# A change to a kernel

A Trainium2 kernel in raw Bass. Each change is traced through the code before it is run; then its result is given, and at the end why.

## The inputs

From the reference program:

~~~python
kernel_name = 'mk_xattn_ffn_d4_seqx_r4_a17d77'
~~~

The reference program's inputs, by name, type and shape:

~~~text
x: float32 [8, 256, 256]
ctx_1024: float32 [8, 77, 256]
fside_SxS2_0: float32 [256, 77]
L0_xattn_Wq: float32 [16, 256, 16]
L0_xattn_bq: float32 [16, 16]
L0_xattn_Wk: float32 [16, 256, 16]
L0_xattn_bk: float32 [16, 16]
L0_xattn_Wv: float32 [16, 256, 16]
L0_xattn_bv: float32 [16, 16]
L0_xattn_Wo: float32 [256, 256]
L0_xattn_bo: float32 [256]
L0_ffn_w1: float32 [1024, 256]
L0_ffn_conv_w: float32 [1024, 1, 3]
L0_ffn_conv_b: float32 [1024]
L0_ffn_w2: float32 [256, 1024]
L1_xattn_Wq: float32 [256, 256]
L1_xattn_Wk: float32 [256, 256]
L1_xattn_Wv: float32 [256, 256]
L1_xattn_Wp: float32 [256, 256]
L1_xattn_bp: float32 [256]
L1_xattn_ln_g: float32 [16]
L1_xattn_ln_b: float32 [16]
L1_ffn_in_proj_w: float32 [768, 256]
L1_ffn_in_proj_b: float32 [768]
L1_ffn_out_w: float32 [256, 256]
L1_ffn_out_b: float32 [256]
L1_ffn_gate_w: float32 [8, 256]
L1_ffn_gate_b: float32 [8]
L1_ffn_w1: float32 [8, 1024, 256]
L1_ffn_b1: float32 [8, 1024]
L1_ffn_w2: float32 [8, 256, 1024]
L1_ffn_b2: float32 [8, 256]
L1_ffn_ln1_g: float32 [256]
L1_ffn_ln1_b: float32 [256]
L1_ffn_ln2_g: float32 [256]
L1_ffn_ln2_b: float32 [256]
L2_xattn_Wq: float32 [256, 256]
L2_xattn_Wkv: float32 [256, 512]
L2_xattn_Wo: float32 [256, 256]
L2_xattn_rel_bias: float32 [32, 16]
L2_ffn_signatures_raw: float32 [64, 256]
L2_ffn_knot_values: float32 [8]
L2_ffn_temperature: float32 [1]
L2_ffn_compress_w1: float32 [256, 64]
L2_ffn_compress_b1: float32 [64]
L2_ffn_compress_w2: float32 [64, 2]
L2_ffn_compress_b2: float32 [2]
L2_ffn_spline_w1: float32 [64, 2, 16]
L2_ffn_spline_b1: float32 [64, 16]
L2_ffn_spline_w2: float32 [64, 16, 1]
L2_ffn_spline_b2: float32 [64, 1]
L2_ffn_directions: float32 [64, 256]
L2_ffn_norm_gamma: float32 [256]
L2_ffn_norm_beta: float32 [256]
L2_ffn_output_scale: float32 [1]
L3_ffn_weight: float32 [256, 256]
~~~

## The kernel

This version passes the check below. Parts that the changes do not touch are left out, as marked.

~~~python
from contextlib import ExitStack
import numpy as np
import concourse.bass as bass
from concourse import mybir
F32 = mybir.dt.float32
BF16 = mybir.dt.bfloat16
U32 = mybir.dt.uint32
ALU = mybir.AluOpType
ACT = mybir.ActivationFunctionType
AX = mybir.AxisListType
P = 128
B = 8
S = 256
T = S // P
NT = B * T
D = 256
C = D // P
S2 = 77
H = 16
# ... lines 20 to 22 left out
FF = 1024
FC = FF // P
E = 8
G = 128
NTILES = 64
NCL = 8
TPC = NTILES // NCL
GRID = 16
COMP = 64
KNOTS = 8
BUCKETS = 32
NREL = S + S2 - 1
TABLE = 3 * GRID + GRID + 1 + D
# ... lines 36 to 42 stand in the diff
    out = (rel > 0).astype(np.int32) * half
    rel = np.abs(rel)
    far = np.log(np.maximum(rel, 1).astype(np.float32) / np.float32(exact)) / np.float32(np.log(128 / exact))
    far = exact + (far * np.float32(half - exact)).astype(np.int32)
    return out + np.where(rel < exact, rel, np.minimum(far, half - 1))
PACK0 = dict(ident=P, ones=P, blk=HC, iota=NTILES,
# ... lines 49 to 51 left out
PACK1 = dict(before=P, in_w=C * 3 * D, in_b=3 * D, out_w=C * D, out_b=D, gate_w=C * E, gate_b=E, eb1=E * FC, eb2=D,
# ... lines 53 to 69 left out
    def inc(self, ins):
        ins.then_inc(self.sem, 1)
        self.n += 1
        if self.reg is None:
            self.base += 1
            self.n = 0
    def sync(self):
        value = self.base + self.n
        if self.reg is not None:
            value = self.reg * self.per + value
        self.eng.wait_ge(self.sem, value)
    def link(self, ins):
        self.inc(ins)
        self.sync()
def program(nc, pack0, pack1, pack2, x_in, ctx_in, ctxT_in, w1T_in, w2T_in, ew1_in, ew2_in, out):
    with ExitStack() as ctx:
        def sb(name, shape, dt=F32):
            return ctx.enter_context(nc.sbuf_tensor(name, shape, dt))
        def sem(name):
            return ctx.enter_context(nc.semaphore(name))
        def sems(stage, *names):
            return {"stage": stage, **{n: sem(f"{stage}_{n}") for n in names}}
        X = sb("X", [P, NT, D])
# ... lines 93 to 95 left out
        W1 = sb("W1", [P, N1])
        BIAS2 = sb("BIAS2", [P, T, H, S2])
        big = sb("big", [P, 4 * NT * D])
        scr = sb("scr", [P, 12288])
        identb = sb("identb", [P, P], BF16)
        neghalf = sb("neghalf", [P, NT * H])
        PS = ctx.enter_context(nc.psum_tensor("PS", [P, 8, 512], F32))
        assert N2 + KEEP0 <= N0, (N2 + KEEP0, N0)
        w = {}
        for tensor, pack, at in ((W0, PACK0, 0), (W1, PACK1, 0), (W0, PACK2, KEEP0)):
# ... lines 106 to 108 left out
        ident, ones, blk, iota = w["ident"], w["ones"], w["blk"], w["iota"]
        def kc(name, n):
            return w[name].rearrange("p (c n) -> p c n", c=C)
        def bank(b, n=512, at=0, parts=P):
            return PS[0:parts, b, at:at + n]
        class Cut:
            def __init__(self, tensor, at=0, end=None):
                self.t, self.at, self.end = tensor, at, end
            def __call__(self, n, parts=P, dt=F32):
                words = n if dt != BF16 else n // 2
                v = self.t[0:parts, self.at:self.at + words]
                self.at += words
                assert self.end is None or self.at <= self.end, (self.at, self.end)
                assert self.at <= self.t.shape[1], self.at
                return v.bitcast(BF16) if dt == BF16 else v
# ... lines 124 to 133 left out
        dve_chain = sem("dve_chain")
        consts_ready = sem("consts_ready")
        out_stored = sem("out_stored")
        def stage_end(eng, name):
            eng.drain().then_inc(stage_done, 1)
            eng.wait_ge(stage_done, 4 * stage_number[name])
        var_ready, rstd_ready, z_ready = (sem(n) for n in ("var_ready", "rstd_ready", "z_ready"))
        def nth(s, i):
            return i + B * NORMS.index(s["stage"])
        def ln_dve(ch, v, i, s, z, src=None):
# ... lines 144 to 172 left out
        CHUNKS = [min(P * c, HS - P) for c in range(NCH)]
# ... lines 174 to 177 left out
        for c in range(NCH):
            at, done = CHUNKS[c], (CHUNKS[c - 1] + P if c else 0)
# ... lines 180 to 186 left out
        F_END = 3 * C * FF + FC * (S + 2) + FC * 3 * P
# ... lines 188 to 199 left out
        F_END = C * FF + FC * D + (C * FF + FC * D) // 2 + FC * (S + 2) + FC * 3 * P
# ... lines 201 to 210 left out
        cut = Cut(big, C * FF + FC * D, F_END)
# ... lines 212 to 231 left out
        at_ = sems("att", "w_centered", "k_psum", "v_psum", "v_kept", "vb_zero", "vb_done", "ring_full", "ring_free",
                   "var_ready", "rstd_ready", "z_ready", "s_full", "s_free", "max_ready", "sub_ready", "p_ready",
                   "o_full", "on_ready", "ot_full", "ot_ready", "y_full", "y_done",
                   "ksq_ready", "kvar_ready", "kr_ready", "kn_ready", "kb_ready", "qsq_ready", "qvar_ready", "qr_ready", "qn_ready", "xb_ready", "vb_done_too")
        AHEAD = {0: 2, 1: 3, 2: 2}
        KR_EARLY = 4
        def extras(lay, u):
# ... lines 239 to 245 stand in the diff
            return first + ([("q", j)] if j < B else [])
        def ring_order(lay):
            if lay == 1:
                yield from (("z", 0), ("q", 0), ("z", 1), ("q", 1), ("kt", 0), ("qt", 0), ("z", 2), ("q", 2), ("kt", 1), ("qt", 1))
            else:
                yield from (("z", 0), ("q", 0), ("z", 1), ("q", 1))
            for u in range(NT):
# ... lines 253 to 258 stand in the diff
                ring[(lay_,) + key_] = len(ring)
        def ring_bank(lay, *key):
            return 4 + ring[(lay,) + key] % 2
        def PTILE(lay, u):
            return NT * lay + u
# ... lines 264 to 274 left out
        def att_dve(v, ch, lay):
            s = at_
            def stats_of(j):
                b = j % 2
                if j >= 2:
                    v.wait_ge(s["z_ready"], SAMPLE(lay, j) - 1)
                for t in range(T):
                    ch.inc(v.bn_stats(a_stats[b][:, t, :], X[:, T * j + t, :]))
                ch.sync()
                for t in range(T):
                    ch.inc(v.bn_aggr(a_mv[b][:, t, :], a_stats[b][:, t, :]))
                ch.sync()
                v.tensor_scalar(a_ve[b], a_mv[b][:, :, 1], EPS, None, ALU.add).then_inc(s["var_ready"], 1)
            def z_of(j):
                b = j % 2
                if j >= 2:
                    v.wait_ge(s["ring_full"], ring[(lay, "z", j - 2)] + 1)
                v.wait_ge(s["rstd_ready"], SAMPLE(lay, j) + 1)
# ... lines 293 to 296 left out
            def scores(u):
                t = u % T
                sc, mx = a_sc[lay][u % 3], a_mx[u % 3]
                v.wait_ge(s["s_full"], PTILE(lay, u) + 1)
                if u >= 3:
                    v.wait_ge(s["ring_full"], ring[(lay, "p", u - 3, 2)] + 1)
# ... lines 303 to 319 left out
            def normed(u):
                o3 = bank(6 + u % 2, H * (DH + 1)).rearrange("p (h d) -> p h d", h=H)
                v.wait_ge(s["o_full"], PTILE(lay, u) + 1)
                if u:
                    v.wait_ge(s["on_ready"], PTILE(lay, u))
# ... lines 325 to 327 left out
            def residual(u):
                if lay != 2:
# ... lines 330 to 335 stand in the diff
                    w3 = w[name].rearrange("p (g d) -> p g d", d=DH)
                    ch.link(v.tensor_reduce(wsum, w3, AX.X, ALU.add))
                    ch.link(v.tensor_scalar(wsum, wsum, 1.0 / DH, None, ALU.mult))
                    v.tensor_tensor(w3, w3, wsum.unsqueeze(2).broadcast_to([P, C * H, DH]), ALU.subtract).then_inc(s["w_centered"], 1)
# ... lines 340 to 343 left out
            def query_vars(j):
                v.wait_ge(s["qsq_ready"], j + 1)
                ch.link(v.tensor_reduce(a_qvar[j % 2], a_qsq.rearrange("p (g d) -> p g d", d=DH), AX.X, ALU.add))
                v.tensor_scalar(a_qvar[j % 2], a_qvar[j % 2], 1.0 / DH, EPS, ALU.mult, ALU.add).then_inc(s["qvar_ready"], 1)
# ... lines 348 to 392 left out
            for u in range(NT + 1):
                i, odd = divmod(u, 2)
# ... lines 395 to 407 left out
                if j < B:
                    if odd:
# ... lines 410 to 415 stand in the diff
            ch.link(v.tensor_reduce(a_kvar[:, n * 2 * H:(n + 1) * 2 * H],
                                    a_ksq[:, n * 2 * D:(n + 1) * 2 * D].rearrange("p (g d) -> p g d", d=DH), AX.X, ALU.add))
            v.tensor_scalar(a_kvar[:, n * 2 * H:(n + 1) * 2 * H], a_kvar[:, n * 2 * H:(n + 1) * 2 * H], 1.0 / DH, EPS,
# ... lines 419 to 421 left out
        def vb_zeroed(g, lay):
            g.memset(a_VB[lay].rearrange("p c k b d -> p (c k b d)"), 0.0).then_inc(at_["vb_zero"], 1)
        def v_ones(g, lay):
            g.memset(a_V[lay][:, :, :, DH:DH + 1].rearrange("p h b d -> p (h b) d"), 1.0).then_inc(at_["vb_zero"], 1)
        def key_rstd(g, j):
            g.wait_ge(at_["kvar_ready"], j // 2 + 1)
            g.tensor_tensor(a_kr[:, j * H:(j + 1) * H], a_kvar[:, j * H:(j + 1) * H], neghalf[0:S2, 0:H],
                            ALU.pow).then_inc(at_["kr_ready"], 1)
        def att_pool(g, lay):
# ... lines 431 to 434 left out
            def biased(j):
                bias = w["bo0" if lay == 0 else "bp1"].unsqueeze(1).broadcast_to([P, T, D])
                g.wait_ge(s["z_ready"], SAMPLE(lay, j) + 1)
                xs = X[:, T * j:T * j + T, :]
                g.tensor_tensor(xs, xs, bias, ALU.add).then_inc(s["xb_ready"], 1)
# ... lines 440 to 445 stand in the diff
            def subtracted(u):
                sc3 = a_sc[lay][u % 3].rearrange("p (h s) -> p h s", h=H)
                g.wait_ge(s["max_ready"], S_FREE(lay, u))
                g.tensor_tensor(sc3, sc3, a_mx[u % 3].unsqueeze(2).broadcast_to([P, H, S2]),
                                ALU.subtract).then_inc(s["sub_ready"], 1)
# ... lines 451 to 467 left out
            for u in range(NT):
                i, odd = divmod(u, 2)
                if lay != 1 and u + 2 < NT:
                    subtracted(u + 2)
                if lay == 1 and not odd and i + 2 < B:
                    if i + 2 >= KR_EARLY:
                        key_rstd(g, i + 2)
                    query_rstd(i + 2)
                if lay != 2 and not odd and i + 1 < B:
# ... lines 477 to 482 stand in the diff
            a.activation(a_V[lay][:, :, 2 * n:2 * n + 2, 0:DH].rearrange("p h b d -> p b h d"),
                         bank(b, parts=S2).rearrange("p (b h d) -> p b h d", b=2, h=H),
                         ACT.Copy).then_inc(s["v_kept"], 1)
        def rows_kept(a, n, b):
            s = at_
            a.wait_ge(s["k_psum"], 4 + n + 1)
            a.activation(a_k1[:, n * 2 * D:(n + 1) * 2 * D], bank(b, parts=S2), ACT.Copy)
            a.activation(a_ksq[:, n * 2 * D:(n + 1) * 2 * D], bank(b, parts=S2), ACT.Square).then_inc(s["ksq_ready"], 1)
        def att_act(a, lay):
            s = at_
            scale = {0: DH ** -0.5, 1: 1.0, 2: 1.0}[lay]
            def taken(*key):
                a.wait_ge(s["ring_full"], ring[(lay,) + key] + 1)
            def extra(kind, j):
                taken(kind, j)
# ... lines 498 to 503 stand in the diff
                            ins = a.activation(a_KB[lay][:, m, w2, j, :], bank(b, S2, m * S2), ACT.Identity,
                                               bias=a_bpar[:, w2:w2 + 1], scale=a_gpar[:, w2:w2 + 1])
                    ins.then_inc(s["ring_free"], 1)
                elif kind == "qt":
                    a.activation(a_QT[j % 2], bank(b).rearrange("p (c n) -> p c n", c=C), ACT.Identity,
                                 bias=a_gq[:, 1:2], scale=a_gq[:, 0:1]).then_inc(s["ring_free"], 1)
                elif lay == 1:
                    if j:
                        a.wait_ge(s["qvar_ready"], j)
                    a.activation(a_qsq, bank(b), ACT.Square).then_inc(s["qsq_ready"], 1)
                    a.activation(a_q1[j % 2], bank(b), ACT.Copy).then_inc(s["ring_free"], 1)
                elif lay == 0:
                    for m in range(C):
                        ins = a.activation(a_QT[j % 2][:, m, :], bank(b, S, m * S), ACT.Identity, bias=w["bq0"][:, m:m + 1])
                    ins.then_inc(s["ring_free"], 1)
                else:
                    a.activation(a_QT[j % 2], bank(b).rearrange("p (c n) -> p c n", c=C), ACT.Copy).then_inc(s["ring_free"], 1)
            def exps(u):
                a.wait_ge(s["sub_ready"], PTILE(lay, u) + 1)
                a.activation(a_sc[lay][u % 3], a_sc[lay][u % 3], ACT.Exp, scale=scale).then_inc(s["p_ready"], 1)
            def probs(u, g):
                taken("p", u, g)
                n = 4 if g < 2 else 2
                a.activation(a_PT[u % 2][:, 4 * g:4 * g + n, :], bank(ring_bank(lay, "p", u, g), n * P).rearrange("p (c n) -> p c n", c=n),
                             ACT.Copy).then_inc(s["ring_free"], 1)
            def outs(u):
                a.wait_ge(s["ot_full"], PTILE(lay, u) + 1)
                a.activation(a_OT, bank(6 + u % 2, D).rearrange("p (c n) -> p c n", c=C), ACT.Copy).then_inc(s["ot_ready"], 1)
# ... lines 532 to 538 left out
            if lay == 0:
                a.wait_ge(s["v_psum"], 6)
                a.activation(w["bo0"], bank(7, D), ACT.Copy)
                a.activation(w["bp1"], bank(7, D, D), ACT.Copy).then_inc(s["w_centered"], 1)
# ... lines 543 to 549 left out
            for u in range(NT + 1):
# ... lines 551 to 557 left out
                if u + 1 < NT:
                    exps(u + 1)
# ... lines 560 to 565 stand in the diff
                    ins = pe.matmul(bank(b, D, r * D, S2), CTXT[:, k, 2 * n + r, :], wt[:, k, :], start=(k == 0), stop=(k == C - 1))
            return ins
        def keys_made(pe, lay, n, b):
            wk = kc(f"wk{lay}", D)
# ... lines 570 to 577 left out
            ins.then_inc(at_["k_psum"], 1)
        def values_made(pe, lay, n, b):
            by_position(pe, kc(f"wv{lay}", D), b, n).then_inc(at_["v_psum"], 1)
        def att_pe(pe, lay):
# ... lines 582 to 598 left out
            def take(*key):
                n = ring[(lay,) + key]
                if n >= 2:
                    pe.wait_ge(s["ring_free"], n - 1)
                return 4 + n % 2
            def extra(kind, j):
                b = take(kind, j)
                if kind == "z":
                    pe.wait_ge(s["z_ready"], SAMPLE(lay, j) + 1)
# ... lines 608 to 613 stand in the diff
                        ins = pe.transpose(bank(b, S2, m * S2), a_k1[:, j * D + m * P:j * D + (m + 1) * P], ident[0:S2, 0:S2])
                elif kind == "qt":
                    pe.wait_ge(s["qn_ready"], j + 1)
                    for t in range(T):
                        for m in range(C):
                            at = t * D + m * P
                            ins = pe.transpose(bank(b, P, m * S + t * P), a_q1[j % 2][:, at:at + P], ident)
                else:
                    pe.wait_ge(s["ring_free"], ring[(lay, "z", j)] + 1)
                    for r in range(2):
                        for k in range(C):
                            if lay == 1:
                                ins = pe.matmul(bank(b, D, r * D), a_zT[lay][j % 2][:, k, r * P:(r + 1) * P], wq[:, k, :],
                                                start=(k == 0), stop=(k == C - 1))
                            else:
                                ins = pe.matmul(bank(b, S, r * S), wq[:, k, r * P:(r + 1) * P], a_zT[lay][j % 2][:, k, :],
                                                start=(k == 0), stop=(k == C - 1))
                ins.then_inc(s["ring_full"], 1)
            def scores(u):
                i, t = divmod(u, T)
                if t == 0:
                    pe.wait_ge(s["ring_free"], ring[(lay, "qt" if lay == 1 else "q", i)] + 1)
                if u == 0 and lay != 1:
                    pe.wait_ge(s["kb_ready"], 4 * (lay // 2) + 4)
                if lay == 1:
                    if u:
                        pe.wait_ge(s["sub_ready"], PTILE(lay, u))
# ... lines 641 to 648 left out
            def probs(u, g):
                b = take("p", u, g)
                if g == 0:
                    pe.wait_ge(s["p_ready"], PTILE(lay, u) + 1)
                for k in range(4 if g < 2 else 2):
                    at = CHUNKS[4 * g + k]
# ... lines 655 to 672 left out
            def turned(u):
                pe.wait_ge(s["on_ready"], PTILE(lay, u) + 1)
# ... lines 675 to 677 left out
            def projected(u):
                pe.wait_ge(s["ot_ready"], PTILE(lay, u) + 1)
# ... lines 680 to 706 left out
            for u in range(NT + 1):
# ... lines 708 to 717 left out
                    outputs(u, 1)
                if u >= 1:
# ... lines 720 to 725 stand in the diff
        f_w1 = cut(C * FF)
        f_w2 = cut(FC * D)
# ... lines 728 to 731 left out
        cut = Cut(scr)
# ... lines 733 to 755 left out
        ffn0 = sems("ffn0", "wsum_ready", "wsum_psum", "taps_ready", "w_ready", "wide1_ready", "zT_psum", "zT_ready", "h_psum", "g_ready", "y_psum", "silu_ready", "amax_ready", "amaxT_psum",
# ... lines 757 to 762 left out
        def ffn0_dve(v, ch):
            s = ffn0
            def stats_of(i):
                b = i % 2
                for t in range(T):
                    ch.inc(v.bn_stats(f_stats[b][:, t, :], X[:, T * i + t, :]))
                ch.sync()
                for t in range(T):
                    ch.inc(v.bn_aggr(f_mv[b][:, t, :], f_stats[b][:, t, :]))
                ch.sync()
                v.tensor_scalar(f_ve[b], f_mv[b][:, :, 1], EPS, None, ALU.add).then_inc(var_ready, 1)
# ... lines 774 to 892 left out
        def ffn0_act(a):
# ... lines 894 to 906 left out
            def silus(i, p):
# ... lines 908 to 910 left out
                for f in (2 * p, 2 * p + 1):
                    ins = a.activation(f_y[i % 2][:, f, :], bank(2 + p % 2, S, (f % 2) * S), ACT.Silu,
                                       bias=w["conv_b"][:, f:f + 1])
# ... lines 914 to 1024 left out
        cut = Cut(big)
# ... lines 1026 to 1029 left out
        cut = Cut(scr, FF * C + FC * D)
# ... lines 1031 to 1036 left out
        cut = Cut(scr)
# ... lines 1038 to 1073 left out
        cut = Cut(scr, 8192)
# ... lines 1075 to 1084 left out
        qkv = sems("qkv", "var_ready", "rstd_ready", "z_ready", "zT_psum", "zT_ready", "qkv_psum", "q_evac", "v_evac", "z_kept", "bias_psum", "bias_ready")
        samp = sems("samp", "row8_ready", "eb2_psum", "eb2_kept", "v_loaded", "prod_ready", "b_dve", "b_pe", "sub_ready", "exp_ready",
                    "vprod_ready", "d_psum", "cT_ready", "y_full", "y_taken", "var_ready", "rstd_ready", "x1_ready", "xT_psum", "xT_ready",
                    "top_ready", "texp_ready", "sel_ready", "slot_ready")
        rows_zeroed, rows_scattered = sem("rows_zeroed"), sem("rows_scattered")
        moe = sems("moe", "xT_psum", "xT_ready", "h_psum", "h_act", "h_dve", "y_psum", "y_dve", "y_sent")
# ... lines 1091 to 1093 left out
        norm2 = sems("norm2")
# ... lines 1095 to 1114 left out
            v.tensor_scalar(q_rstd, q_mv[:, :, 1], EPS, None, ALU.add).then_inc(s["var_ready"], 1)
# ... lines 1116 to 1136 left out
            g.sem_inc(s["z_kept"], 2)
            g.wait_ge(s["var_ready"], 1)
            g.tensor_tensor(q_rstd, q_rstd, neghalf[:, 0:NT], ALU.pow).then_inc(s["rstd_ready"], 1)
# ... lines 1140 to 1147 left out
            a.sem_inc(s["zT_ready"], 2)
# ... lines 1149 to 1161 left out
        def qkv_pe(pe):
            s = qkv
            in_w = kc("in_w", 3 * D)
# ... lines 1165 to 1169 left out
            pe.sem_inc(s["zT_psum"], 2)
# ... lines 1171 to 1225 left out
        def bias_products(pe, n, b):
            t, k0, kn = BIAS_PARTS[n]
            for k in range(k0, k0 + kn, 4):
                at = t * P + (S2 - 1) - k
# ... lines 1230 to 1272 left out
                v.tensor_scalar(s_ve[u % 2], s_mv[u % 2][:, 1:2], EPS, None, ALU.add).then_inc(s["var_ready"], 1)
# ... lines 1274 to 1404 left out
                g.tensor_tensor(s_rstd[u % 2], s_ve[u % 2], neghalf[:, 0:1], ALU.pow).then_inc(s["rstd_ready"], 1)
# ... lines 1406 to 1461 left out
        def samp_pe(pe):
            s = samp
            out_w, gate_w = kc("out_w", D), kc("gate_w", E)
# ... lines 1465 to 1651 left out
        def norm2_dve(v, ch):
# ... lines 1653 to 1669 left out
            def added(i):
                y = n_y[i % 2]
                v.wait_ge(rstd_ready, nth(s, i) + 1)
# ... lines 1673 to 1687 left out
        def norm2_pool(g):
            s = norm2
            def rstd_of(i):
                g.wait_ge(var_ready, nth(s, i) + 1)
                g.tensor_tensor(n_rstd[i % 2], n_ve[i % 2], neghalf[:, 0:T], ALU.pow).then_inc(rstd_ready, 1)
# ... lines 1693 to 1698 left out
        def norm2_act(a):
            values_kept(a, 2, 0, 6)
            values_kept(a, 2, 1, 7)
            for n in range(4):
                m, half = n // 2, n % 2
                a.wait_ge(at_["k_psum"], 8 + n + 1)
# ... lines 1705 to 1707 left out
                ins.then_inc(at_["kb_ready"], 1)
# ... lines 1709 to 1712 left out
        def norm2_pe(pe):
# ... lines 1714 to 1717 left out
                keys_made(pe, 2, n, n)
            for n in range(2, 4):
                pe.wait_ge(at_["v_kept"], 8 + n - 1)
                values_made(pe, 2, n, 6 + n % 2)
            pe.wait_ge(rows_zeroed, 16 * 9)
            for n in range(len(BIAS_PARTS)):
                if BIAS_BANKS[n] == 0:
# ... lines 1725 to 1732 stand in the diff
        r_pick = cut(NT * NTILES)
        r_comp = cut(NT * 2).rearrange("p (n j) -> p n j", n=NT)
# ... lines 1735 to 1757 stand in the diff
            ch.inc(v.tensor_scalar(r_q, raw, 0.3, None, ALU.is_gt))
# ... lines 1759 to 1839 stand in the diff
            ch.link(v.reciprocal(r_temp, r_temp))
            ch.link(v.tensor_tensor(r_dk[:, 0:KNOTS - 1], w["knots"][:, 1:KNOTS], w["knots"][:, 0:KNOTS - 1], ALU.subtract))
            io = iota[:, 0:NCL].unsqueeze(1).broadcast_to([P, NT, NCL])
# ... lines 1843 to 1849 stand in the diff
                ch.link(v.reciprocal(g_v, g_v))
                ch.link(v.tensor_scalar(g_v, g_v, float(KNOTS - 1), None, ALU.mult))
                ch.link(v.tensor_scalar(g_low, g_v, ROUND, ROUND, ALU.add, ALU.subtract))
                ch.link(v.tensor_tensor(g_val, g_low, g_v, ALU.is_gt))
                ch.link(v.tensor_tensor(g_low, g_low, g_val, ALU.subtract))
                ch.link(v.tensor_scalar(g_low, g_low, float(KNOTS - 2), None, ALU.min))
                ch.link(v.tensor_tensor(g_in, steps, g_low.unsqueeze(2).broadcast_to(segment), ALU.is_equal))
                ch.inc(v.tensor_tensor(g_at, g_in, w["knots"][:, 0:KNOTS - 1].unsqueeze(1).broadcast_to(segment), ALU.mult))
                ch.link(v.tensor_tensor(g_in, g_in, r_dk[:, 0:KNOTS - 1].unsqueeze(1).broadcast_to(segment), ALU.mult))
                ch.inc(v.tensor_reduce(g_val, g_at, AX.X, ALU.add))
                ch.inc(v.tensor_tensor(g_v, g_v, g_low, ALU.subtract))
                ch.link(v.tensor_reduce(g_dif, g_in, AX.X, ALU.add))
                ch.link(v.tensor_tensor(g_v, g_v, g_dif, ALU.mult))
                ch.link(v.tensor_tensor(g_val, g_val, g_v, ALU.add))
                return g_val.rearrange("p (n c) -> p n c", n=NT)
            def first_max(src, onehot):
                ch.link(v.tensor_reduce(r_m, src, AX.X, ALU.max))
                ch.link(v.tensor_tensor(r_eq, src, r_m.unsqueeze(2).broadcast_to([P, NT, NCL]), ALU.is_equal))
                ch.link(v.tensor_scalar(r_eq, r_eq, -float(NCL), float(NCL), ALU.mult, ALU.add))
# ... lines 1869 to 1883 stand in the diff
        def gates_pool(g):
# ... lines 1885 to 1895 stand in the diff
        b_y = cut(T * D).rearrange("p (t d) -> p t d", t=T)
        b_xb = [cut(T * D).rearrange("p (t d) -> p t d", t=T) for _ in range(2)]
        b_ohT = cut(P)
        b_ln = {}
        for kind in "scf":
# ... lines 1901 to 1922 left out
        tail = sems("tail", "var_ready", "rstd_ready", "cz_ready",
# ... lines 1924 to 1945 left out
        def tail_dve(v, ch):
            s = tail
            w3 = kc("w3", D)
            def stats_of(kind, i, src):
                stats, mv_, ve_, rstd_ = b_ln[kind]
                for t in range(T):
                    ch.inc(v.bn_stats(stats[:, t, :], src(t)))
                ch.sync()
                for t in range(T):
                    ch.inc(v.bn_aggr(mv_[:, t, :], stats[:, t, :]))
                ch.sync()
                v.tensor_scalar(ve_, mv_[:, :, 1], EPS, None, ALU.add).then_inc(s["var_ready"], 1)
# ... lines 1958 to 2049 left out
                g.tensor_tensor(rstd_, ve_, neghalf[:, 0:T], ALU.pow).then_inc(s["rstd_ready"], 1)
# ... lines 2051 to 2092 left out
        def tail_pe(pe):
# ... lines 2094 to 2096 left out
            def turn(kind, i):
# ... lines 2098 to 2174 left out
        def out_sp(sp):
            for i in range(B):
                sp.wait_ge(tail["x_ready"], i + 1)
# ... lines 2178 to 2182 left out
        def _(sp):
# ... lines 2184 to 2190 left out
            sp.dma_start(W1[:, :], pack1).then_inc(in_w2, 16)
# ... lines 2192 to 2205 left out
        def _(g):
            g.memset(neghalf[:, :], -0.5).then_inc(consts_ready, 1)
# ... lines 2208 to 2216 left out
            stage_end(g, "qkv")
            samp_pool(g)
            stage_end(g, "samp")
            moe_pool(g)
            stage_end(g, "moe")
            norm2_pool(g)
# ... lines 2223 to 2230 stand in the diff
        @block.scalar
        def _(a):
# ... lines 2233 to 2235 left out
            stage_end(a, "att0")
# ... lines 2237 to 2241 left out
            stage_end(a, "qkv")
            samp_act(a)
            stage_end(a, "samp")
            moe_act(a)
            stage_end(a, "moe")
            norm2_act(a)
# ... lines 2248 to 2255 stand in the diff
        @block.tensor
        def _(pe):
# ... lines 2258 to 2260 left out
            stage_end(pe, "att0")
            ffn0_pe(pe)
            stage_end(pe, "ffn0")
            att_pe(pe, 1)
            stage_end(pe, "att1")
            qkv_pe(pe)
            stage_end(pe, "qkv")
            samp_pe(pe)
# ... lines 2269 to 2280 stand in the diff
        @block.vector
        def _(v):
# ... lines 2283 to 2285 left out
            ch.inc(v.tensor_copy(identb[:, :], ident))
# ... lines 2287 to 2289 left out
            stage_end(v, "ffn0")
            att_dve(v, ch, 1)
            stage_end(v, "att1")
            qkv_dve(v, ch)
            stage_end(v, "qkv")
            samp_dve(v, ch)
# ... lines 2296 to 2307 stand in the diff
def _rows(a):
    return a.reshape(-1, P, a.shape[1]).transpose(1, 0, 2).reshape(P, -1)
# ... lines 2310 to 2328 left out
def kernel(**inputs):
# ... lines 2330 to 2335 left out
    parts0 = dict(
        ident=np.eye(P, dtype=np.float32), ones=np.ones((P, P), np.float32),
# ... lines 2338 to 2347 left out
    parts1 = dict(
        before=np.triu(np.ones((P, P), np.float32), 1),
        in_w=_rows(a["L1_ffn_in_proj_w"].T), in_b=_row(a["L1_ffn_in_proj_b"]),
        out_w=_rows(a["L1_ffn_out_w"].T), out_b=_row(a["L1_ffn_out_b"]),
# ... lines 2352 to 2360 left out
    parts2 = dict(
# ... lines 2362 to 2365 left out
        cb1=_pad(a["L2_ffn_compress_b1"][:, None]), cw2=_pad(a["L2_ffn_compress_w2"]), cb2=_all(a["L2_ffn_compress_b2"]),
# ... lines 2367 to 2375 left out
    args, sent = [], {}
    for name, array in arrays.items():
        sent[name] = np.ascontiguousarray(array)
        args.append(nc.dram_tensor(name, array.shape, F32, kind="ExternalInput").ap())
    args.append(nc.dram_tensor("out", (B, S, D), F32, kind="ExternalOutput").ap())
# ... lines 2381 to 2383 left out
~~~

## The check

Each version is built for the chip and then run in the instruction-level simulator with its race detector on. The run must end, and the outputs must be finite and agree with the reference within bounds. A version can fail by a data race, a semaphore race, a deadlock, NaN or inf, wrong values, a read of memory that it has not written, or a refusal by the build. The simulator fills memory that was never written with NaN and refuses most reads of bytes that still belong to an earlier tile. The race detector takes semaphore waits and drains, with what follows from them, as order. Queue order serves between TensorE's matmuls and transposes, except in the row-tile case below; on another engine it does not order a compute instruction's write after an earlier compute instruction's read, whatever the distance. It also counts as data races, when nothing orders them, two engines on one PSUM bank and 32-partition quadrant, reads included; two matmuls from different row tiles of one tiling mode into one bank and quadrant; and two Pool instructions in which different Q7 cores both read or both write the same 16 partitions, the cores being counted from each operand's start partition. A wait on an engine's compute instruction covers its earlier compute instructions. Most reads of SBUF or PSUM bytes last written under another tensor's name are refused, padding included.

## Change 1, to the kernel above

~~~diff
--- before.py
+++ after.py
@@ -36,7 +36,7 @@
 EPS = 1e-5
 ROUND = 1.5 * 2.0 ** 23
 NORMS = ("ffn0", "norm2", "spline", "ctx3", "ffn3")
-STAGES = ("att0", "ffn0", "att1", "qkv", "samp", "moe", "norm2", "att2", "route", "gates", "tail")
+STAGES = ("att0", "ffn0", "att1", "qkv", "samp", "moe", "norm2", "att2", "gates", "tail")
 def relative_bucket(rel):
     half = BUCKETS // 2
     exact = half // 2
@@ -239,7 +239,8 @@
             i, odd = divmod(u, 2)
             j = i + AHEAD[lay]
             if lay != 1:
-                return [("q" if odd else "z", j)] if j < B else []
+                early = [("q" if odd else "z", j)] if j < B else []
+                return early + ([("rs" if odd else "rz", i - 2)] if lay == 2 and i >= 2 else [])
             if not odd:
                 return [("z", j)] if j < B else []
             first = [("kt", j - 1), ("qt", j - 1)] if j - 1 < B else []
@@ -253,6 +254,9 @@
                 for g in range(3):
                     yield ("p", u, g)
                 yield from extras(lay, u)
+            if lay == 2:
+                for u in range(NT, NT + 4):
+                    yield from extras(lay, u)
         ring = {}
         for lay_ in range(3):
             for key_ in ring_order(lay_):
@@ -330,6 +334,23 @@
                     v.wait_ge(s["xb_ready"], SAMPLE(lay, u // T) + 1)
                 v.wait_ge(s["y_full"], PTILE(lay, u) + 1)
                 v.tensor_tensor(X[:, u, :], bank(6 + u % 2, D, D), X[:, u, :], ALU.add).then_inc(s["y_done"], 1)
+            def row_stats(k):
+                v.wait_ge(s["y_done"], PTILE(2, 2 * k + 1) + 1)
+                if k >= 2:
+                    v.wait_ge(route["z_kept"], k - 1)
+                for t in range(T):
+                    ch.inc(v.bn_stats(r_stats[k % 2][:, t, :], X[:, T * k + t, :]))
+                ch.sync()
+                for t in range(T):
+                    ch.inc(v.bn_aggr(r_mv[k % 2][:, t, :], r_stats[k % 2][:, t, :]))
+                ch.sync()
+                v.tensor_scalar(r_ve[k % 2], r_mv[k % 2][:, :, 1], EPS, None, ALU.add).then_inc(route["var_ready"], 1)
+            def row_normed(k):
+                v.wait_ge(route["rstd_ready"], k + 1)
+                for t in range(T):
+                    ins = v.tensor_scalar(r_Z[:, T * k + t, :], X[:, T * k + t, :], r_mv[k % 2][:, t, 0:1], r_rstd[k % 2][:, t:t + 1],
+                                          ALU.subtract, ALU.mult)
+                ins.then_inc(route["z_kept"], 1)
             def centered():
                 v.wait_ge(in_ffn, 48)
                 for name, wsum in zip(("wk1", "wq1"), a_wsum):
@@ -410,6 +431,13 @@
                         z_of(j)
                     else:
                         stats_of(j)
+                if lay == 2 and u >= 2:
+                    if not odd:
+                        row_stats(i - 1)
+                    elif u >= 3:
+                        row_normed(i - 1)
+            if lay == 2:
+                row_normed(B - 1)
         def key_vars(v, ch, n):
             s = at_
             v.wait_ge(s["ksq_ready"], n + 1)
@@ -440,6 +468,9 @@
             def rstd_of(j):
                 g.wait_ge(s["var_ready"], SAMPLE(lay, j) + 1)
                 g.tensor_tensor(a_rstd[j % 2], a_ve[j % 2], neghalf[:, 0:T], ALU.pow).then_inc(s["rstd_ready"], 1)
+            def row_rstd(k):
+                g.wait_ge(route["var_ready"], k + 1)
+                g.tensor_tensor(r_rstd[k % 2], r_ve[k % 2], neghalf[:, 0:T], ALU.pow).then_inc(route["rstd_ready"], 1)
             def query_rstd(j):
                 g.wait_ge(s["qvar_ready"], j + 1)
                 g.tensor_tensor(a_qr[j % 2], a_qvar[j % 2], neghalf[:, 0:T * H], ALU.pow).then_inc(s["qr_ready"], 1)
@@ -477,6 +508,10 @@
                     biased(i + 1)
                 if not odd and i + AHEAD[lay] + 1 < B:
                     rstd_of(i + AHEAD[lay] + 1)
+                if lay == 2 and not odd and i >= 1:
+                    row_rstd(i - 1)
+            if lay == 2:
+                row_rstd(B - 1)
         def values_kept(a, lay, n, b):
             s = at_
             a.wait_ge(s["v_psum"], 4 * lay + n + 1 + (2 if lay else 0))
@@ -498,6 +533,11 @@
                 b = ring_bank(lay, kind, j)
                 if kind == "z":
                     a.activation(a_zT[lay][j % 2], bank(b).rearrange("p (c n) -> p c n", c=C), ACT.Copy).then_inc(s["ring_free"], 1)
+                elif kind == "rz":
+                    a.activation(r_zT[j % 2], bank(b).rearrange("p (c n) -> p c n", c=C), ACT.Copy).then_inc(s["ring_free"], 1)
+                elif kind == "rs":
+                    a.activation(r_SC[:, T * j:T * j + T, :], bank(b, T * NS, S).rearrange("p (t k) -> p t k", t=T), ACT.Copy)
+                    a.activation(r_h[:, j * S:(j + 1) * S], bank(b, S, 0, COMP), ACT.Copy).then_inc(s["ring_free"], 1)
                 elif kind == "kt":
                     for m in range(C):
                         for w2 in range(2):
@@ -560,6 +600,10 @@
                 if u < NT:
                     for kind, j in extras(lay, u):
                         extra(kind, j)
+            if lay == 2:
+                for u in range(NT, NT + 4):
+                    for kind, j in extras(lay, u):
+                        extra(kind, j)
         def by_position(pe, wt, b, n):
             for r in range(2):
                 for k in range(C):
@@ -608,6 +652,20 @@
                     for t in range(T):
                         for c in range(C):
                             ins = pe.transpose(bank(b, P, c * S + t * P), a_z[lay][j % 2][:, t, c * P:(c + 1) * P], ident)
+                elif kind == "rz":
+                    pe.wait_ge(route["z_kept"], j + 1)
+                    for t in range(T):
+                        for c in range(C):
+                            ins = pe.transpose(bank(b, P, c * S + t * P), r_Z[:, T * j + t, c * P:(c + 1) * P], ident)
+                elif kind == "rs":
+                    pe.wait_ge(s["ring_free"], ring[(lay, "rz", j)] + 1)
+                    cw1 = kc("cw1", COMP)
+                    for k in range(C):
+                        pe.matmul(bank(b, S, 0, COMP), cw1[:, k, :], r_zT[j % 2][:, k, :], start=(k == 0), stop=(k == C - 1))
+                    for t in range(T):
+                        for k in range(C):
+                            ins = pe.matmul(bank(b, NS, S + t * NS), r_zT[j % 2][:, k, t * P:(t + 1) * P], r_sigT[:, k, :],
+                                            start=(k == 0), stop=(k == C - 1))
                 elif kind == "kt":
                     pe.wait_ge(s["kn_ready"], j + 1)
                     for m in range(C):
@@ -720,6 +778,10 @@
                     projected(u - 1)
                 if u < NT:
                     outputs(u, 2).then_inc(s["o_full"], 1)
+                    for kind, j in extras(lay, u):
+                        extra(kind, j)
+            if lay == 2:
+                for u in range(NT, NT + 4):
                     for kind, j in extras(lay, u):
                         extra(kind, j)
         cut = Cut(big)
@@ -1725,8 +1787,8 @@
                     pe.wait_ge(at_["kb_ready"], 8)
                 bias_products(pe, n, BIAS_BANKS[n])
         NS = NCL + NTILES
-        cut = Cut(big)
-        r_Z = cut(NT * D).rearrange("p (n d) -> p n d", n=NT)
+        r_Z = big[:, F_END:F_END + NT * D].rearrange("p (n d) -> p n d", n=NT)
+        cut = Cut(big, 0, F_END)
         g_v, g_low, g_val, g_dif = (cut(NT * NCL) for _ in range(4))
         g_in, g_at = (cut(NT * NCL * (KNOTS - 1)).rearrange("p (n k) -> p n k", k=KNOTS - 1) for _ in range(2))
         r_OH = cut(NT * NTILES).rearrange("p (n c l) -> p n c l", n=NT, c=NCL)
@@ -1735,23 +1797,23 @@
         r_ohc, r_ohl, r_eq, r_sel = (cut(NT * NCL).rearrange("p (n c) -> p n c", n=NT) for _ in range(4))
         r_m = cut(NT)
         r_ix = cut(NT)
-        cut = Cut(scr)
+        cut = Cut(W1, P, P + PACK1["in_w"] + PACK1["in_b"] + PACK1["out_w"])
+        r_SC = cut(NT * NS).rearrange("p (n k) -> p n k", n=NT)
+        r_sigT = cut(C * NS).rearrange("p (c n) -> p c n", c=C)
+        r_cs = cut(C * NCL).rearrange("p (c n) -> p c n", c=C)
+        r_q, r_ql = (W1[0:NTILES, cut.at + n * D:cut.at + (n + 1) * D] for n in range(2))
         r_zT = [cut(C * S).rearrange("p (c s) -> p c s", c=C) for _ in range(2)]
         r_stats = [cut(T * 6).rearrange("p (t s) -> p t s", t=T) for _ in range(2)]
         r_mv = [cut(T * 2).rearrange("p (t s) -> p t s", t=T) for _ in range(2)]
         r_ve = [cut(T) for _ in range(2)]
         r_rstd = [cut(T) for _ in range(2)]
-        r_q = cut(D, parts=NTILES)
-        r_ql = cut(D, parts=NTILES)
-        r_sigT = cut(C * NS).rearrange("p (c n) -> p c n", c=C)
-        r_cs = cut(C * NCL).rearrange("p (c n) -> p c n", c=C)
-        r_h = [cut(S, parts=COMP) for _ in range(2)]
+        r_h = sb("r_h", [COMP, B * S])[:, :]
         r_temp = csmall(1)
         r_dk = csmall(KNOTS)
-        route = sems("route", "sig_ready", "sig_psum", "sigT_ready", "var_ready", "rstd_ready", "zT_psum", "zT_ready", "z_kept",
-                     "h_psum", "h_ready", "comp_psum", "cp_ready")
+        route = sems("route", "sig_ready", "sig_psum", "sigT_ready", "var_ready", "rstd_ready", "z_kept",
+                     "h_ready", "comp_psum", "cp_ready")
         gates = sems("gates", "arg_ready", "exp_ready")
-        def route_dve(v, ch):
+        def signatures_dve(v, ch):
             s = route
             v.wait_ge(in_w2, 32)
             raw = w["sig"][0:NTILES, :]
@@ -1759,81 +1821,32 @@
             ch.link(v.tensor_scalar(r_ql, raw, -0.3, None, ALU.is_lt))
             v.tensor_tensor(r_q, r_q, r_ql, ALU.subtract).then_inc(s["sig_ready"], 1)
             v.wait_ge(s["sig_psum"], 1)
-            sig_ps = bank(0, C * NTILES)
+            sig_ps = bank(4, C * NTILES)
             ch.link(v.tensor_reduce(r_cs, sig_ps.rearrange("p (c n l) -> p c n l", c=C, n=NCL), AX.X, ALU.add))
             ch.inc(v.tensor_copy(r_sigT[:, :, NCL:NS], sig_ps.rearrange("p (c n) -> p c n", c=C)))
             ch.link(v.tensor_scalar(r_sigT[:, :, 0:NCL], r_cs, 0.0, None, ALU.is_gt))
             ch.link(v.tensor_scalar(r_cs, r_cs, 0.0, None, ALU.is_lt))
             v.tensor_tensor(r_sigT[:, :, 0:NCL], r_sigT[:, :, 0:NCL], r_cs, ALU.subtract).then_inc(s["sigT_ready"], 1)
-            def stats_of(i):
-                for t in range(T):
-                    ch.inc(v.bn_stats(r_stats[i % 2][:, t, :], X[:, T * i + t, :]))
-                ch.sync()
-                for t in range(T):
-                    ch.inc(v.bn_aggr(r_mv[i % 2][:, t, :], r_stats[i % 2][:, t, :]))
-                ch.sync()
-                v.tensor_scalar(r_ve[i % 2], r_mv[i % 2][:, :, 1], EPS, None, ALU.add).then_inc(s["var_ready"], 1)
-            stats_of(0)
-            stats_of(1)
-            for i in range(B):
-                v.wait_ge(s["rstd_ready"], i + 1)
-                for t in range(T):
-                    ins = v.tensor_scalar(r_Z[:, T * i + t, :], X[:, T * i + t, :], r_mv[i % 2][:, t, 0:1], r_rstd[i % 2][:, t:t + 1],
-                                          ALU.subtract, ALU.mult)
-                ins.then_inc(s["z_kept"], 1)
-                if i + 2 < B:
-                    v.wait_ge(s["z_kept"], i + 1)
-                    stats_of(i + 2)
+        def signatures_pe(pe):
+            s = route
+            pe.wait_ge(s["sig_ready"], 1)
+            for c in range(C):
+                ins = pe.transpose(bank(4, NTILES, c * NTILES), r_q[:, c * P:(c + 1) * P], ident[0:NTILES, 0:NTILES])
+            ins.then_inc(s["sig_psum"], 1)
+        def compressed_act(a):
+            s = route
+            a.activation(r_h, r_h, ACT.Gelu, bias=w["cb1"][0:COMP, :]).then_inc(s["h_ready"], 1)
+        def compressed_pe(pe):
+            s = route
+            pe.wait_ge(s["h_ready"], 1)
+            for n in range(NT):
+                ins = pe.matmul(bank(3, 2, 2 * n), r_h[:, n * P:(n + 1) * P], w["cw2"][0:COMP, :], start=True, stop=True)
+            ins.then_inc(s["comp_psum"], 1)
+        def compressed_dve(v):
+            s = route
             v.wait_ge(s["comp_psum"], 1)
             cb2 = w["cb2"].unsqueeze(1).broadcast_to([P, NT, 2])
             v.tensor_tensor(r_comp, bank(3, NT * 2).rearrange("p (n j) -> p n j", n=NT), cb2, ALU.add).then_inc(s["cp_ready"], 1)
-        def route_pool(g):
-            s = route
-            for i in range(B):
-                g.wait_ge(s["var_ready"], i + 1)
-                g.tensor_tensor(r_rstd[i % 2], r_ve[i % 2], neghalf[:, 0:T], ALU.pow).then_inc(s["rstd_ready"], 1)
-        def route_act(a):
-            s = route
-            for i in range(B):
-                a.wait_ge(s["zT_psum"], i + 1)
-                a.activation(r_zT[i % 2], bank(0).rearrange("p (c n) -> p c n", c=C), ACT.Copy).then_inc(s["zT_ready"], 1)
-                a.wait_ge(s["h_psum"], i + 1)
-                a.activation(r_h[i % 2], bank(1 + i % 2, S, 0, COMP), ACT.Gelu, bias=w["cb1"][0:COMP, :]).then_inc(s["h_ready"], 1)
-            a.wait_ge(s["cp_ready"], 1)
-            a.activation(r_comp, r_comp, ACT.Tanh)
-        def route_pe(pe):
-            s = route
-            cw1 = kc("cw1", COMP)
-            pe.wait_ge(s["sig_ready"], 1)
-            for c in range(C):
-                ins = pe.transpose(bank(0, NTILES, c * NTILES), r_q[:, c * P:(c + 1) * P], ident[0:NTILES, 0:NTILES])
-            ins.then_inc(s["sig_psum"], 1)
-            pe.wait_ge(s["sigT_ready"], 1)
-            def compressed(i):
-                pe.wait_ge(s["h_ready"], i + 1)
-                for t in range(T):
-                    ins = pe.matmul(bank(3, 2, 2 * (T * i + t)), r_h[i % 2][:, t * P:(t + 1) * P], w["cw2"][0:COMP, :], start=True, stop=True)
-                return ins
-            for i in range(B):
-                pe.wait_ge(s["z_kept"], i + 1)
-                if i:
-                    pe.wait_ge(s["zT_ready"], i)
-                for t in range(T):
-                    for c in range(C):
-                        ins = pe.transpose(bank(0, P, c * S + t * P), r_Z[:, T * i + t, c * P:(c + 1) * P], ident)
-                ins.then_inc(s["zT_psum"], 1)
-                if i:
-                    compressed(i - 1)
-                pe.wait_ge(s["zT_ready"], i + 1)
-                for k in range(C):
-                    ins = pe.matmul(bank(1 + i % 2, S, 0, COMP), cw1[:, k, :], r_zT[i % 2][:, k, :], start=(k == 0), stop=(k == C - 1))
-                ins.then_inc(s["h_psum"], 1)
-                for t in range(T):
-                    n = T * i + t
-                    for k in range(C):
-                        ins = pe.matmul(bank(4 + n // 4, NS, (n % 4) * NS), r_zT[i % 2][:, k, t * P:(t + 1) * P], r_sigT[:, k, :],
-                                        start=(k == 0), stop=(k == C - 1))
-            compressed(B - 1).then_inc(s["comp_psum"], 1)
         def gates_dve(v, ch):
             s = gates
             ch.link(v.tensor_scalar(r_temp, w["temp"], 1e-6, None, ALU.add))
@@ -1843,7 +1856,7 @@
             segment = [P, NT * NCL, KNOTS - 1]
             steps = iota[:, 0:KNOTS - 1].unsqueeze(1).broadcast_to(segment)
             def calibrated(scores, turn):
-                args = g_v.rearrange("p (b t c) -> p b t c", b=4, t=4) if turn == 0 else g_v.rearrange("p (n c) -> p n c", n=NT)
+                args = g_v.rearrange("p (n c) -> p n c", n=NT)
                 v.tensor_scalar(args, scores, r_temp, -87.0, ALU.mult, ALU.max).then_inc(s["arg_ready"], 1)
                 v.wait_ge(s["exp_ready"], turn + 1)
                 ch.link(v.tensor_scalar(g_v, g_v, 1.0, None, ALU.add))
@@ -1869,15 +1882,13 @@
                 ch.link(v.tensor_tensor(r_eq, r_eq, io, ALU.add))
                 ch.link(v.tensor_reduce(r_ix, r_eq, AX.X, ALU.min))
                 ch.link(v.tensor_tensor(onehot, io, r_ix.unsqueeze(2).broadcast_to([P, NT, NCL]), ALU.is_equal))
-            SC4 = PS[:, 4:8, 0:4 * NS].rearrange("p b (t k) -> p b t k", t=4)
-            first_max(calibrated(SC4[:, :, :, 0:NCL], 0), r_ohc)
+            v.wait_ge(at_["ring_free"], ring[2, "rs", B - 1] + 1)
+            first_max(calibrated(r_SC[:, :, 0:NCL], 0), r_ohc)
             pick = r_pick.rearrange("p (n c l) -> p n c l", n=NT, c=NCL)
-            for n in range(4):
-                ch.inc(v.tensor_tensor(pick[:, 4 * n:4 * n + 4, :, :],
-                                       SC4[:, n, :, NCL:NS].rearrange("p t (c l) -> p t c l", c=NCL),
-                                       r_ohc[:, 4 * n:4 * n + 4, :].unsqueeze(3).broadcast_to([P, 4, NCL, TPC]), ALU.mult))
-            ch.sync()
+            ch.link(v.tensor_tensor(pick, r_SC[:, :, NCL:NS].rearrange("p n (c l) -> p n c l", c=NCL),
+                                    r_ohc.unsqueeze(3).broadcast_to([P, NT, NCL, TPC]), ALU.mult))
             ch.link(v.tensor_reduce(r_sel, pick.rearrange("p n c l -> p n l c"), AX.X, ALU.add))
+            compressed_dve(v)
             first_max(calibrated(r_sel, 1), r_ohl)
             ch.link(v.tensor_tensor(r_OH, r_ohc.unsqueeze(3).broadcast_to([P, NT, NCL, TPC]),
                                     r_ohl.unsqueeze(2).broadcast_to([P, NT, NCL, TPC]), ALU.mult))
@@ -1885,11 +1896,14 @@
             pass
         def gates_act(a):
             s = gates
+            compressed_act(a)
             for turn in range(2):
                 a.wait_ge(s["arg_ready"], turn + 1)
                 a.activation(g_v, g_v, ACT.Exp, scale=-1.0).then_inc(s["exp_ready"], 1)
+            a.wait_ge(route["cp_ready"], 1)
+            a.activation(r_comp, r_comp, ACT.Tanh)
         def gates_pe(pe):
-            pass
+            compressed_pe(pe)
         cut = Cut(scr)
         b_hh, b_h2 = (cut(T * GRID).rearrange("p (t g) -> p t g", t=T) for _ in range(2))
         b_mag = cut(T)
@@ -2223,8 +2237,6 @@
             stage_end(g, "norm2")
             att_pool(g, 2)
             stage_end(g, "att2")
-            route_pool(g)
-            stage_end(g, "route")
             gates_pool(g)
             stage_end(g, "gates")
             tail_pool(g)
@@ -2248,8 +2260,6 @@
             stage_end(a, "norm2")
             att_act(a, 2)
             stage_end(a, "att2")
-            route_act(a)
-            stage_end(a, "route")
             gates_act(a)
             stage_end(a, "gates")
             tail_act(a)
@@ -2269,12 +2279,11 @@
             stage_end(pe, "samp")
             moe_pe(pe)
             stage_end(pe, "moe")
+            signatures_pe(pe)
             norm2_pe(pe)
             stage_end(pe, "norm2")
             att_pe(pe, 2)
             stage_end(pe, "att2")
-            route_pe(pe)
-            stage_end(pe, "route")
             gates_pe(pe)
             stage_end(pe, "gates")
             tail_pe(pe)
@@ -2296,12 +2305,11 @@
             stage_end(v, "samp")
             moe_dve(v, ch)
             stage_end(v, "moe")
+            signatures_dve(v, ch)
             norm2_dve(v, ch)
             stage_end(v, "norm2")
             att_dve(v, ch, 2)
             stage_end(v, "att2")
-            route_dve(v, ch)
-            stage_end(v, "route")
             gates_dve(v, ch)
             stage_end(v, "gates")
             tail_dve(v, ch)
~~~

### Trace

1. The hunks, in order.
 - STAGES drops "route".
 - `extras` adds ("rz", i-2) and ("rs", i-2) for lay 2, and `ring_order` adds u = 16..19.
 - DVE gets `row_stats` and `row_normed` inside att2, on r_stats, r_mv, r_ve and r_Z.
 - Pool gets `row_rstd`.
 - ACT gets "rz" into r_zT, and "rs" into r_SC and r_h.
 - PE gets the transposes and products of these in ring banks 4 and 5.
 - r_Z moves to `big[:, F_END:...]`, the small buffers move to W1, and r_h becomes a new tensor.
 - The signatures move to bank 4 and run between moe and norm2.
 - The compression runs in gates on bank 3, with comp_psum and cp_ready.
 - The gates read r_SC instead of PS.
 - The engine programs lose the route stage and call `signatures_pe` and `signatures_dve` before norm2.

2. Ring keys. For u = 4, i = 2, the list is z4 then rz0. For u = 5 it is q4 then rs0. At u = 15, i = 7 gives rs5. The tail u = 16..19 gives rz6, rs6, rz7, rs7, since j = 10 or 11 exceeds B. All three walkers (order, PE, ACT) end with the same four trips. `take` waits for `ring_free` n-1, and each new ACT branch increments it once, on its last instruction. The counts match.

3. Can att2 lock up? At even u = 2k+2, DVE calls `row_stats(k)`, needing `y_done` of tile 2k+1. Pool calls `row_rstd(k)` in its own trip 2k+2, after `rstd_of(k+4)`. DVE waits for it at u = 2k+3. The call of `stats_of` stands before `row_stats` in the same DVE trip, so the earlier variance does not depend on the later rstd. PE needs z_kept 1 at u = 4, and DVE gives it at u = 3. At the end, u = 16 runs `row_stats(7)`, Pool's trailing `row_rstd(7)` answers, and `row_normed(7)` follows. The trip lines that place `scores` and `residual` are left out; the printed part shows no cycle.

4. Reuse of the row buffers. `row_stats(2)` waits z_kept 1, so r_mv[0] and r_ve[0] are free. The variance for k = 2 follows that wait, so Pool's write of r_rstd[0] comes after DVE's read of it. ACT writes r_zT[0] for rz2 after ring_full of rz2, which follows rs0 on PE. These are ordered.

5. Spaces. F_END = 2048 + 2048 + 2048 + 2064 + 3072 = 11280. r_Z ends at 11280 + 4096 = 15376, below 16384. W1 cut: 1152 + 144 + 16 + 1024 + 24 + 8 + 4 + 4 = 2376, against 1536 + 768 + 512 = 2816. r_q and r_ql share bytes with r_zT, at 1312 to 1824. They are read in `signatures_dve` and `signatures_pe`, and r_zT is written in att2, with the norm2 stage end between. in_w and out_w serve qkv and samp, both over by then. r_h adds 8 KiB, and the total cannot be formed because N0 and N1 are left out. Whether att2 buffers reach past F_END is also left out.

6. Bank contents of "rs". h takes columns 0..255 on 64 partitions, and the scores take 256..399. Each group is finished before the next start. By the Trainium skill's PSUM page a start clears bits and not data, so finished sums survive. ACT reads exactly the written columns.

7. Gates. `gates_dve` waits ring_free of rs7, which covers r_SC. The Gelu reads r_h after ACT's own writes, with the drain of the att2 stage end between. PE waits h_ready, and DVE waits comp_psum before bank 3. ACT's Tanh waits cp_ready. The order of arg_ready and exp_ready on ACT comes before cp_ready: turn 1 needs arg_ready 2, which DVE gives after `compressed_dve`. No cycle. The flat view g_v for turn 0 has shape [P, 16, 8], which agrees with r_SC[:, :, 0:8].

8. Signatures. PE waits sig_ready, transposes two 64-wide blocks into bank 4 and increments sig_psum. DVE then reads bank 4 twice: `tensor_reduce(r_cs, sig_ps...)` and `tensor_copy(r_sigT[:, :, NCL:NS], sig_ps...)`. The old PE code had `pe.wait_ge(s["sigT_ready"], 1)` before any reuse of its bank. That wait went with `route_pe`, and no printed line waits for sigT_ready now. For r_sigT itself the norm2 stage end serves. Does it serve for bank 4 as well?

9. Following PE past `signatures_pe`: `norm2_pe` begins at once, with no stage end between. It makes keys in banks 0..3 by `keys_made(pe, 2, n, n)`, and values in 6 and 7. Then come `rows_zeroed` at 144 and the loop over BIAS_PARTS with `BIAS_BANKS[n]`. The only wait in the printed loop is kb_ready 8, and only when the bank is 0. Which banks are these? The table is left out, yet its shape can be bounded. BIAS2 holds T*S2*H = 2*77*16 = 2464 words per partition, and a part has one t, as `t, k0, kn` shows. Each t needs 1232 columns, which is three banks of 512, so six parts. The loop has no wait for an evacuation between parts, so six distinct banks are needed. Banks 6 and 7 hold values 2 and 3, whose `v_kept` (11, 12) is not awaited there. The remaining six are 0..5, bank 4 among them. The conditional wait at bank 0 also fits an order in which 4 and 5 come first and need no key evacuation.

10. Does anything order DVE's bank 4 reads before that PE write? `v_kept` comes from ACT, following `v_psum` from PE. `kb_ready` of norm2 comes from ACT after `k_psum`. `rows_zeroed` counts DMAs by its use of 16s. None of these printed increments follows `signatures_dve`. The Trainium skill's page on PSUM says two engines on one bank and quadrant at once collide, and that guarding must be by bank. The transposes of M = 64 give partitions 0..127, so all quadrants meet. PE is likely long past in time, but the detector asks for an order. Lines 1714 to 1717 and the inside of `bias_products` are left out and could hold a wait on DVE, though the earlier code had no reader of bank 4 on DVE here to wait for.

11. Weighing. The ring, row buffers, gates and W1 layout hold in the printed lines. The open place is bank 4: DVE reads it in `signatures_dve` while PE, without waiting for sigT_ready, proceeds to bias products that by the count in step 9 use that bank. The forecast is an unordered PSUM access, with the uncertainty of the unprinted BIAS_BANKS.

Verdict before the run: it fails with a data race (chance of passing: 42 in 100).

### Result

The version failed with a data race.

~~~text
PsumBankConflict: PSUM bank conflict (core 0): PE WRITE(PS) and the earlier DVE READ(PS) both use PSUM bank 4, partitions 0-31, and nothing orders them: the earlier instruction is DVE instruction #1203 and engine PE is only synchronized with DVE instructions through #1201.
Prior Instruction I-11083 : DVE TensorCopy wait:S[dve_chain]>=534 out=[dt.float32@W1_set+1288:[[4916, 128], [72, 2], [1, 64]]] in=[dt.float32@PS_set+2048:[[4096, 128], [1, 128]]]  update:S[dve_chain]++1
Current Instruction I-7238 :  PE Matmult wait:S[rows_zeroed]>=144 out=[dt.float32@PS_set+2048:[[4096, 128], [1, 64]]] in=[dt.float32@zeros_set:[[512, 128], [1, 64]], dt.float32@W1_set+4644:[[4916, 128], [1, 128]]] start_tensor_calc=True stop_tensor_calc=True tile_size=(128, 128) tile_position=(0, 0) 
~~~

## Trying a fix

Steps 8 to 10 found it. DVE instruction #1203 is the `TensorCopy` from bank 4 into `r_sigT`; PE's order reaches only #1201, and the write is the `Matmult` waiting for `rows_zeroed` 144. PE needs the lost `sigT_ready` wait back, placed before any of `norm2_pe`.

~~~diff
--- before.py
+++ after.py
@@ -1834,4 +1834,5 @@
                 ins = pe.transpose(bank(4, NTILES, c * NTILES), r_q[:, c * P:(c + 1) * P], ident[0:NTILES, 0:NTILES])
             ins.then_inc(s["sig_psum"], 1)
+            pe.wait_ge(s["sigT_ready"], 1)
         def compressed_act(a):
             s = route
~~~

`sigT_ready` rises on the last instruction of `signatures_dve`, which follows both bank 4 reads, so every later PE write is ordered after them. DVE needs only `in_w2` and `sig_psum` before that, and PE raises `sig_psum` first, so the wait closes no cycle. The run stopped before att2 and the gates: left-out buffer bounds and the order of trips there could still hide a second fault. Chance of passing: 74 in 100.

The patched version passed the check.

The pass, not tried on a chip, confirms that the lost wait was the fault and that no second one stops this check. The patch cures it but orders more than needed. "placed before any of `norm2_pe`" is too strict: the order must stand before the first bias product in bank 4. The keys in banks 0 to 3 and the values in 6 and 7 are now ordered after signature work on DVE that does not touch those banks.

## Why change 1 failed

The deciding rule, from the check's text and the Trainium skill's PSUM page, is that two engines on one bank and quadrant need an order, reads included. Before the change the signature code ran in route, after the norm2 stage end, and PE waited for `sigT_ready` before reusing its bank 0. A chip has the same missing order: an overlap raises the collision error and can corrupt `r_sigT`. Whether timing lets them overlap is not run.

The trace in hindsight. The forecast was right. Steps 8 to 10 decided it. Step 9 inferred the bank from the size of BIAS2, since BIAS_BANKS and most of `bias_products` are left out; the message confirms the bank and the write. It also settles step 10's doubt about the left-out lines: PE's order stops at #1201, so none of them orders this write after #1203.

Step 10 is false in "The transposes of M = 64 give partitions 0..127": each transpose output has 128 partitions and 64 columns, so M is 128. Its conclusion that all quadrants meet still holds. Steps 3 and 5 left the placement of `scores` and `residual`, the att2 buffer extents and the SBUF total open; the patched version, which differs from the failing one by one wait, settles these for the simulator. The trace named no second fault.

To carry over. When code is moved to stand before other code without a stage end between, check each PSUM bank and quadrant that it reads or writes against the next accesses to them on any other engine, reads included, and look for a wait that was deleted with the old block.
